# A change to a kernel

A Trainium2 kernel in raw Bass. Each change is traced through the code before it is run; then its result is given, and at the end why.

## The inputs

From the reference program:

~~~python
kernel_name = 'mk_perceiver_d1_seqx_r2_97bf9a'
~~~

The reference program's inputs, by name, type and shape:

~~~text
x: float32 [4, 128, 512]
ctx_1024: float32 [4, 2048, 512]
fside_BxS2_0: float32 [4, 2048]
mask_BxS2_bk0: bool [4, 2048]
L0_xattn_Wq_w: float32 [512, 512]
L0_xattn_Wq_b: float32 [512]
L0_xattn_Wkv_w: float32 [1024, 512]
L0_xattn_Wkv_b: float32 [1024]
L0_xattn_out_w: float32 [512, 512]
L0_xattn_out_b: float32 [512]
L0_attn_Wq: float32 [512, 512]
L0_attn_bq: float32 [512]
L0_attn_Wk: float32 [512, 512]
L0_attn_bk: float32 [512]
L0_attn_Wv: float32 [512, 512]
L0_attn_bv: float32 [512]
L0_attn_Wo: float32 [512, 512]
L0_attn_bo: float32 [512]
L0_ffn_gate_w: float32 [512, 8]
L0_ffn_w1: float32 [8, 512, 2048]
L0_ffn_w2: float32 [8, 2048, 512]
~~~

## The kernel

This version passes the check below. Parts that the changes do not touch are left out, as marked.

~~~python
import math
from contextlib import ExitStack
import concourse.bass as bass
from concourse import mybir
ALU = mybir.AluOpType
ACT = mybir.ActivationFunctionType
AX = mybir.AxisListType
F32 = mybir.dt.float32
F32R = mybir.dt.float32r
BF16 = mybir.dt.bfloat16
I32 = mybir.dt.int32
U8 = mybir.dt.uint8
P = 128
B, T, D = 4, 128, 512
SK = 2048
H, DH = 16, 32
KC = D // P
# ... lines 18 to 20 left out
E, F = 8, 2048
CAP = 2 * T // E
FC = F // P
HALF = D // 2
NQ = F // D
SLOTS = 4
HV = DH + 1
MASKED = 1.0e30
EPS_LN = 1e-5
LO, HI = 1e-7, 1.0 - 1e-7
EXP_LO, EXP_HI = math.exp(LO), math.exp(HI)
SCALE = DH ** -0.5
def decoder_layer(nc, x, ctx_t, key_bias, key_mask, wq, bq, wk, bk, wv, bv, wo, bo,
                  sq, sbq, sk, sbk, sv, sbv, so, sbo, gate, w1, w2, out):
    with ExitStack() as ctx:
        def sb(name, shape, dt=F32):
            return ctx.enter_context(nc.sbuf_tensor(name, shape, dt))
        def sem(name):
            return ctx.enter_context(nc.semaphore(name))
# ... lines 40 to 42 left out
        w_hi = sb("w_hi", [P, SLOTS, KC, D], F32R)
        w_lo = sb("w_lo", [P, SLOTS, KC, D], F32R)
        ctx_hi, ctx_lo = w_hi[:, 0, :, 0:P], w_lo[:, 0, :, 0:P]
        x_s = sb("x_s", [P, B, D])
        norm = sb("norm", [P, B, D])
        gcol = sb("gcol", [P, E])
        qk = sb("qk", [P, 2, B, KC, T])
        qt, kt2 = qk[:, 0], qk[:, 1]
        tr_gate = qt
# ... lines 52 to 54 left out
        sums = sb("sums", [P, H])
        cols = sb("cols", [P, 4, KC])
        gate_s = sb("gate_s", [P, KC, E])
        gate_sum = sb("gate_sum", [P, E])
        ones = sb("ones", [P, P])
        ident = sb("ident", [P, P])
        bias3 = sb("bias3", [P, P], BF16)
        ones3 = sb("ones3", [P, P], BF16)
        mc = sb("mc", [P, H])
        negm = sb("negm", [P, H])
        mdiff = sb("mdiff", [P, H])
# ... lines 66 to 71 stand in the diff
        shift = sb("shift", [P, B])
        table = sb("table", [1, 2 * (NJ + 1) + 2], I32)
        gsm = sb("gsm", [P, 4, B * E])
        gred = sb("gred", [P, 4, B])
        top8 = sb("top8", [B * E, 8])
        slot_t = sb("slot_t", [P, B * E])
        iota_s = sb("iota_s", [P, CAP])
        attention = ExitStack()
        def early(name, shape, dt=F32):
            return attention.enter_context(nc.sbuf_tensor(name, shape, dt))
        tr_hi = early("tr_hi", [P, KC, B * T], F32R)
        tr_lo = early("tr_lo", [P, KC, B * T], F32R)
# ... lines 84 to 86 left out
        q_now = early("q_now", [P, KC, T])
# ... lines 88 to 94 left out
        bo_b = early("bo_b", [P, D])
# ... lines 96 to 118 left out
        back_now = sb("back_now", [P, T], F32R)
# ... lines 120 to 123 left out
        norm_hi, norm_lo = (t[:].rearrange("p k n -> p (k n)").rearrange("p (b n) -> p b n", b=B) for t in (tr_hi, tr_lo))
# ... lines 125 to 131 left out
        back = spare[:, 0:E * T].rearrange("p (e t) -> p e t", e=E)
        ps = ctx.enter_context(nc.psum_tensor("ps", [P, 4, 512], F32))
        pk = ctx.enter_context(nc.psum_tensor("pk", [P, 512], F32))
        pv = ctx.enter_context(nc.psum_tensor("pv", [P, 512], F32))
        po = ctx.enter_context(nc.psum_tensor("po", [P, 2, 512], F32))
        banks = [ps[:, 0], ps[:, 1], ps[:, 2], ps[:, 3], pk[:], pv[:], po[:, 0], po[:, 1]]
# ... lines 138 to 141 left out
        in_mask, in_wk, in_wv, in_bo, in_sb, in_gate, in_cols = (sem(f"in_{n}") for n in (
            "mask", "wk", "wv", "bo", "sb", "gate", "cols"))
        in_wq, in_wo, in_sq, in_sk, in_sv, in_so = (sem(f"in_{n}") for n in ("wq", "wo", "sq", "sk", "sv", "so"))
        att_hi_ok = sem("att_hi_ok"); att_lo_ok = sem("att_lo_ok")
        in_x = [sem(f"in_x{b}") for b in range(B)]
        rows_out = sem("rows_out")
        consts = sem("consts")
        act_ok = sem("act_ok"); place_mm = sem("place_mm")
        pick_ok = sem("pick_ok"); table_mm = sem("table_mm"); table_ok = sem("table_ok"); rows_ok = sem("rows_ok")
        ctx_in = sem("ctx_in"); bias_in = sem("bias_in"); ctx_hi_ok = sem("ctx_hi_ok"); ctx_lo_ok = sem("ctx_lo_ok"); k_mm = sem("k_mm"); v_mm = sem("v_mm")
        k_out = sem("k_out"); v_out = sem("v_out"); s_mm = sem("s_mm"); q_staged = sem("q_staged"); q_first = sem("q_first")
        negm_ok = sem("negm_ok"); mdiff_ok = sem("mdiff_ok"); alpha_ok = sem("alpha_ok"); p_ok = sem("p_ok"); pt_mm = sem("pt_mm")
        pt_dve = sem("pt_dve"); pt_act = sem("pt_act"); pv_mm = sem("pv_mm"); ot_out = sem("ot_out"); bt_mm = sem("bt_mm"); summed = sem("summed")
        loop_dve = sem("loop_dve"); total_ok = sem("total_ok")
        var_ok = sem("var_ok"); rstd_ok = sem("rstd_ok"); shift_ok = sem("shift_ok")
        dchain = sem("dchain"); pchain = sem("pchain")
        normed = [sem(f"normed{i}") for i in range(5)]
        tr_mm = [sem(f"tr_mm{i}") for i in range(5)]
        tr_hi_ok = [sem(f"tr_hi_ok{i}") for i in range(5)]
        tr_lo_ok = [sem(f"tr_lo_ok{i}") for i in range(4)]
# ... lines 162 to 168 stand in the diff
        g_mm = sem("g_mm"); gate_mm = sem("gate_mm"); gate_sum_ok = sem("gate_sum_ok"); g_sub = sem("g_sub"); g_exp = sem("g_exp"); g_ok = sem("g_ok"); pt_g = sem("pt_g")
        slot_ok = sem("slot_ok"); slot_mm = sem("slot_mm"); onehot_ok = sem("onehot_ok"); weighted_ok = sem("weighted_ok")
        xin_mm = sem("xin_mm"); xin_dve = sem("xin_dve"); xin_act = sem("xin_act")
        back_mm = sem("back_mm"); back_ok = sem("back_ok")
        raw_in = [sem(f"raw_in{i}") for i in range(2 * NQ)]
        hi_ok = sem("hi_ok"); lo_ok = sem("lo_ok")
        tile_mm = sem("tile_mm")
        x_now_ok = sem("x_now_ok"); xin_hi_ok = sem("xin_hi_ok"); xin_staged = sem("xin_staged"); back_staged = sem("back_staged")
        gelu_ok = sem("gelu_ok"); ht_mm = sem("ht_mm"); ht_hi_ok = sem("ht_hi_ok"); ht_lo_ok = sem("ht_lo_ok")
        y_ok = sem("y_ok"); y_hi_ok = sem("y_hi_ok"); y_lo_ok = sem("y_lo_ok"); sc_mm = sem("sc_mm")
        rounded_ok = sem("rounded_ok"); summed_up = sem("summed_up"); res_ok = sem("res_ok"); res_pool = sem("res_pool"); stored = sem("stored")
        SPLITS = ((wq_s, 2, in_wq), (wv_s, 1, in_wv), (sv_s, 3, in_sv), (wo_s, 2, in_wo), (sq_s, 1, in_sq), (sk_s, 0, in_sk), (so_s, 1, in_so))
        TURN_BANKS = [[0, 1, 2, 3], [4, 4, 0, 7], [5, 4, 1, 2], [4] * 4, [1, 2, 3, 1]]
        V2_BANKS = [3, 0, 1, 4]
        CROSS_BANKS = [5, 4, 1, 2]
        def turned(i, b):
            return banks[TURN_BANKS[i][b]].rearrange("p (k t) -> p k t", k=KC)
        def sums2(b):
            return banks[7 if b % 2 == 0 else 4]
        OUT_BANKS = [5, 5, 5, 7]
        GATHER_BANKS = [0, 1, 4, 5, 7, 6, 2, 3]
        def gathered(c):
            return banks[GATHER_BANKS[c]].rearrange("p (b e s) -> p b e s", b=2, e=E)
        def xin_part(c):
            return xin[:, c % 4].rearrange("p e (b s) -> p b e s", b=B)[:, 2 * (c // 4):2 * (c // 4) + 2]
        def first_part(tensor, c):
            return tensor[:, c % 4].rearrange("p (b s) -> p b s", b=B)[:, 2 * (c // 4):2 * (c // 4) + 2]
        def by_batch(i):
            return gsm[:, i].rearrange("p (b e) -> p b e", b=B)
        def of_batch(tensor, b):
            return tensor[:, :, b * T:(b + 1) * T]
        def probs2(b, half):
            p = big_a if b % 2 == 0 else big_b
# ... lines 202 to 222 left out
        def _(sp):
            for b in range(B):
                sp.dma_start(x_s[:, b], x[b]).then_inc(in_x[b], 16)
# ... lines 226 to 251 left out
            sp.dma_start(bo_b[:], sbo.partition_broadcast(P)).then_inc(in_sb, 16)
# ... lines 253 to 269 left out
            for half in range(2):
                cols = slice(half * HALF, (half + 1) * HALF)
                for b in range(B):
                    sp.wait_ge((res_pool, res_ok)[half], b + 1)
                    sp.dma_start(out[b][:, cols], x_s[:, b, cols]).then_inc(stored, 16)
            sp.wait_ge(stored, 32 * B)
        @block.gpsimd
        def _(pool):
            g = nc.gpsimd
            def inverse_roots(n):
                for b in range(B):
                    pool.wait_ge(var_ok, n * B + b + 1)
                    g.tensor_tensor(rstd[:, b:b + 1], rstd[:, b:b + 1], minus_half[:, b:b + 1], ALU.pow).then_inc(rstd_ok, 1)
            def shifts(n):
                for b in range(B):
                    pool.wait_ge(var_ok, n * B + b + 1)
                    g.tensor_tensor(rstd[:, b:b + 1], rstd[:, b:b + 1], minus_half[:, b:b + 1], ALU.pow).then_inc(rstd_ok, 1)
                    pool.wait_ge(rstd_ok, n * B + b + 1)
                    g.tensor_tensor(shift[:, b:b + 1], aggr[:, b, 0:1], rstd[:, b:b + 1], ALU.mult).then_inc(shift_ok, 1)
            def rows_lo(b):
                pool.wait_ge(norm_hi_ok, b + 1)
                g.tensor_tensor(norm_lo[:, b], norm[:, b], norm_hi[:, b], ALU.subtract).then_inc(norm_lo_ok, 1)
            g.memset(ident[:], 0.0).then_inc(pchain, 1)
# ... lines 293 to 302 left out
            g.affine_select(out=ident[:], in_=ident[:], compare_op=ALU.not_equal, fill=1.0, base=0,
# ... lines 304 to 312 left out
            g.memset(ones[:], 1.0).then_inc(ones_ok, 1)
            inverse_roots(0)
            pool.wait_ge(in_mask, 32)
            g.tensor_scalar(kb_m[:], mask_s[:], 1.0, MASKED, ALU.subtract, ALU.mult).then_inc(rows_ok, 1)
            pool.wait_ge(rows_ok, 1)
            g.tensor_tensor(kb_m[:], kb_m[:], kb_s[:], ALU.add).then_inc(rows_ok, 1)
            for i in range(3):
                pool.wait_ge(rows_ok, 2 * i + 2)
                g.tensor_copy(kb_3[:, i], kb_m[:]).then_inc(rows_ok, 1)
                if i < 2:
                    pool.wait_ge(rows_ok, 2 * i + 3)
                    g.tensor_tensor(kb_m[:], kb_m[:], kb_3[:, i], ALU.subtract).then_inc(rows_ok, 1)
            last = last_chunk(pool)
            pool.wait_ge(q_out, 4)
            with pool.Fori(1, last + 1) as t:
                b = chunk_b(pool, t)
                pool.wait_ge(s_mm, t + 1)
                g.tensor_copy(q_now[:], qt[:, bass.ds(b, 1)].rearrange("p a k n -> p (a k) n")).then_inc(q_staged, 1)
            shifts(1)
            for i in range(KC):
                g.tensor_copy(spread[:, i].rearrange("p (j d) -> p j d", d=DH),
                              ident[:].rearrange("p (j d) -> p j d", d=DH)[:, :, i:i + 1].broadcast_to([P, STRIPS, DH])).then_inc(spread_ok, 1)
            pool.wait_ge(spread_ok, KC)
            g.memset(of_group, 0.0).then_inc(spread_ok, 1)
            pool.wait_ge(spread_ok, KC + 1)
# ... lines 338 to 344 stand in the diff
                pool.wait_ge(onehot_ok, half + 1)
                g.tensor_tensor(weighted.rearrange("p e b s -> p b e s")[:, now], onehot[:, now],
                                by_batch(3)[:, now].unsqueeze(3).broadcast_to([P, 2, E, CAP]), ALU.mult).then_inc(weighted_ok, 1)
            def stage_input(e):
                pool.wait_ge(tile_mm, e * 8 - 4)
                now = xin[:, :, bass.ds(e, 1)].rearrange("p k a n -> p (k a) n")
                g.tensor_copy(x_now[:], now).then_inc(x_now_ok, 1)
                g.tensor_copy(xin_hi[:], now).then_inc(x_now_ok, 1)
                pool.wait_ge(x_now_ok, e * 2)
                g.tensor_tensor(xin_lo[:], x_now[:], xin_hi[:], ALU.subtract).then_inc(xin_staged, 1)
            def stage_back(e):
# ... lines 356 to 364 left out
            for b in range(B):
                pool.wait_ge(rounded_ok, b + 1)
                g.tensor_tensor(x_s[:, b, 0:HALF], x_s[:, b, 0:HALF], rounded[:, b, 0:HALF], ALU.add).then_inc(res_pool, 1)
        @block.scalar
        def _(act):
            a = nc.scalar
            def split_att(n):
                w, slot, landed = SPLITS[n]
                act.wait_ge(landed, 16)
                a.copy(w_hi[:, slot], w).then_inc(att_hi_ok, 1)
            def transposed(i, b):
                act.wait_ge(tr_mm[i], b + 1)
                a.copy(of_batch(tr_hi, b), turned(i, b)).then_inc(tr_hi_ok[i], 1)
# ... lines 378 to 387 left out
            def turned_out(n):
                act.wait_ge(pv_mm, n)
                a.copy(ot_s[:].rearrange("p k t -> p (k t)"), po[:, 0]).then_inc(ot_out, 1)
            def turned_last(t):
                act.wait_ge(pt_mm, 4 * t + 4)
                a.copy(big_b[:, 3 * KC:4 * KC].rearrange("p h k -> p (h k)"), ps[:, 3]).then_inc(pt_act, 1)
            def turned_second(t):
                act.wait_ge(pt_mm, 4 * t + 2)
                a.copy(big_b[:, KC:2 * KC].rearrange("p h k -> p (h k)"), ps[:, 1]).then_inc(pt_act, 1)
            def normed_cross(b):
                act.wait_ge(shift_ok, b + 1)
                a.activation(norm[:, b], x_s[:, b], ACT.Identity, bias=shift[:, b:b + 1], scale=rstd[:, b:b + 1]).then_inc(normed[2], 1)
# ... lines 400 to 415 left out
            def split_chunk(t):
                act.wait_ge(ctx_in, t * 16 + 16)
                act.wait_ge(v_mm, t + 1)
                a.copy(ctx_hi, ctx_s[:]).then_inc(ctx_hi_ok, 1)
# ... lines 420 to 425 left out
            act.dma_start(bo_b[:], bo.partition_broadcast(P)).then_inc(in_bo, 16)
# ... lines 427 to 457 left out
            transposed(2, 1)
            split_att(4)
            transposed(1, 3)
            normed_cross(2)
            transposed(2, 2)
            normed_cross(3)
            transposed(2, 3)
            split_att(5)
            for c in range(KC):
                act.wait_ge(q2_mm, c + 1)
# ... lines 468 to 476 stand in the diff
                a.activation(kt2[:, :, c], ps[:, c].rearrange("p (b t) -> p b t", b=B), ACT.Identity,
                             bias=cols[:, 3, c:c + 1]).then_inc(q2_act, 1)
                if c == 1:
                    split_first(2, o_mm)
            split_first(0, k2_mm)
            def exps2(b, half):
                act.wait_ge(s2_mm, b + 1)
                if b >= 2:
                    act.wait_ge(pv2_mm, b - 1)
                a.activation(probs2(b, half), ps[:, 2 * half:2 * half + 2].rearrange("p c n -> p (c n)"), ACT.Exp).then_inc(e2_ok, 1)
            def values_copy(b):
                act.wait_ge(pv2_mm, b + 1)
                a.copy(norm[:, b], po[:, 0]).then_inc(ot2_out, 1)
            def attended_hi(b):
                act.wait_ge(ot_ok, b + 1)
                a.copy(of_batch(tr_hi, b), norm[:, b].rearrange("p (k t) -> p k t", k=KC)).then_inc(tr_hi_ok[3], 1)
# ... lines 493 to 498 stand in the diff
            values_copy(0)
            exps2(2, 0)
            exps2(2, 1)
            attended_hi(0)
            values_copy(1)
            exps2(3, 0)
            exps2(3, 1)
            attended_hi(1)
            values_copy(2)
            split_first(3, v2_mm)
            attended_hi(2)
            values_copy(3)
            def normed_rows(b):
                act.wait_ge(shift_ok, B + b + 1)
                a.activation(norm[:, b], x_s[:, b], ACT.Identity, bias=shift[:, b:b + 1], scale=rstd[:, b:b + 1]).then_inc(normed[4], 1)
            def rows_hi(b):
                act.wait_ge(normed[4], b + 1)
                a.copy(norm_hi[:, b], norm[:, b]).then_inc(norm_hi_ok, 1)
            normed_rows(0)
            gate_transposed(0)
            attended_hi(3)
# ... lines 520 to 528 stand in the diff
            act.wait_ge(g_sub, 1)
# ... lines 530 to 536 stand in the diff
            def all_experts(c):
                act.wait_ge(first_lo_ok, c + 1)
                a.copy(xin_part(c), gathered(c)).then_inc(xin_act, 1)
            first_hi(0)
            first_hi(1)
            all_experts(0)
            first_hi(2)
            first_hi(3)
            all_experts(1)
            for c in range(4, 8):
                first_hi(c)
            for c in range(4, 8):
                all_experts(c)
            def split_hi(e, i):
                act.wait_ge(raw_in[i], e * 16 + 16)
                act.wait_ge(tile_mm, e * 8 + (i - SLOTS + 1))
                a.copy(w_hi[:, i % SLOTS], att_w[:, i]).then_inc(hi_ok, 1)
# ... lines 554 to 558 left out
            def transposed_hi(e, q):
                act.wait_ge(ht_mm, e * 4 + (q + 1))
                a.copy(ht_hi[:, q * 4:q * 4 + 4].rearrange("p c n -> p (c n)"), po[:, 1]).then_inc(ht_hi_ok, 1)
            def expert(e, more):
# ... lines 563 to 581 left out
                a.copy(y_hi[:], y_s[:]).then_inc(y_hi_ok, 1)
            def last_half(half):
                cols = slice(half * HALF, (half + 1) * HALF)
# ... lines 585 to 587 left out
                a.copy(y_hi[:, cols], y_s[:, cols]).then_inc(y_hi_ok, 1)
                for b in range(B):
                    act.wait_ge(summed_up, half * B + b + 1)
                    a.copy(rounded[:, b, cols], ps[:, b, cols]).then_inc(rounded_ok, 1)
# ... lines 592 to 598 left out
        def _(dve):
            v = nc.vector
            links = [0]
            def link(ins):
                ins.then_inc(dchain, 1)
                links[0] += 1
                dve.wait_ge(dchain, links[0])
            def statistics(b, negate=False):
                link(v.bn_stats(stats[:, b], x_s[:, b]))
                link(v.bn_aggr(aggr[:, b], stats[:, b]))
                if negate:
                    negated_mean(b)
                v.tensor_scalar(rstd[:, b:b + 1], aggr[:, b, 1:2], EPS_LN, None, ALU.add).then_inc(var_ok, 1)
            def negated_mean(b):
                link(v.tensor_scalar(aggr[:, b, 0:1], aggr[:, b, 0:1], -1.0, None, ALU.mult))
            def normed_batch(i, b):
                dve.wait_ge(rstd_ok, (i and B) + i // 4 * B + b + 1)
                v.tensor_scalar(norm[:, b], x_s[:, b], aggr[:, b, 0:1], rstd[:, b:b + 1],
                                ALU.subtract, ALU.mult).then_inc(normed[i], 1)
            def transposed(i, b):
                dve.wait_ge(tr_hi_ok[i], b + 1)
                v.tensor_tensor(of_batch(tr_lo, b), turned(i, b), of_batch(tr_hi, b), ALU.subtract).then_inc(tr_lo_ok[i], 1)
            def split_att(n):
                w, slot, _ = SPLITS[n]
                dve.wait_ge(att_hi_ok, n + 1)
                v.tensor_tensor(w_lo[:, slot], w, w_hi[:, slot], ALU.subtract).then_inc(att_lo_ok, 1)
# ... lines 625 to 627 left out
            link(v.tensor_scalar(idx[:, 2:3], idx[:, 0:1], float(NCH), None, ALU.is_ge))
            for b in range(2, B):
                link(v.scalar_tensor_tensor(idx[:, 2:3], idx[:, 0:1], float(b * NCH), idx[:, 2:3], ALU.is_ge, ALU.add))
            link(v.scalar_tensor_tensor(idx[:, 1:2], idx[:, 2:3], -float(NCH), idx[:, 0:1], ALU.mult, ALU.add))
            link(v.tensor_scalar(idx[:, 6:7], idx[:, 1:2], float(NCH - 1), None, ALU.is_equal))
            dve.wait_ge(in_mask, 32)
            link(v.tensor_reduce(idx[:, 3:4], mask_s[:], AX.X, ALU.max))
# ... lines 635 to 641 left out
            link(v.tensor_copy(idx[:, 4:5], pv[0:NJ, 0:1]))
# ... lines 643 to 648 left out
            for i in range(2):
                v.tensor_scalar(table[:, n_at + i:n_at + i + 1], pv[0:1, n_at:n_at + 1], -1.0 - i, None, ALU.add).then_inc(table_ok, 1)
# ... lines 651 to 657 left out
            def v_evacuate(t):
                dve.wait_ge(v_mm, t + 2)
                v.tensor_tensor(v_s[:, 0].rearrange("p (j g) d -> p j g d", j=STRIPS)[:, :, :, 0:DH],
                                heads(pv[:]), heads(bv_b[:]), ALU.add).then_inc(v_out, 1)
            def split_chunk(t):
                dve.wait_ge(ctx_hi_ok, t + 1)
                v.tensor_tensor(ctx_lo, ctx_s[:], ctx_hi, ALU.subtract).then_inc(ctx_lo_ok, 1)
            def k_evacuate(t):
                dve.wait_ge(k_mm, t + 1)
                v.tensor_tensor(kt_s[:], pk[:].rearrange("p (g k) -> p g k", g=KC),
                                cols[:, 1].unsqueeze(2).broadcast_to([P, KC, P]), ALU.add).then_inc(k_out, 1)
# ... lines 669 to 672 left out
            def queries(c):
                dve.wait_ge(q_mm, c + 1)
                v.tensor_scalar(q_now[:, c], ps[:, c, 0:T], cols[:, 0, c:c + 1], SCALE, ALU.add, ALU.mult).then_inc(q_first, 1)
                v.tensor_scalar(qt[:, :, c], ps[:, c].rearrange("p (b t) -> p b t", b=B), cols[:, 0, c:c + 1],
                                SCALE, ALU.add, ALU.mult).then_inc(q_out, 1)
            queries(0)
            dve.wait_ge(in_bo, 16)
            for b in range(B):
                ins = v.tensor_tensor(x_s[:, b], x_s[:, b], bo_b[:], ALU.add)
            link(ins)
# ... lines 683 to 696 left out
            def maximum(t, nm, half):
                dve.wait_ge(s_mm, t + 2)
                hs = slice(8 * half, 8 * half + 8)
# ... lines 700 to 703 left out
            def moved_maxima(t, nm):
                dve.wait_ge(negm_ok, 2 * t + 2)
                v.tensor_tensor(mdiff[:], negm[:], nm, ALU.subtract).then_inc(mdiff_ok, 1)
# ... lines 707 to 716 left out
            def add_values(t, n):
# ... lines 718 to 720 left out
                v.tensor_tensor(st, st, po[:, 1], ALU.add).then_inc(summed, 1)
            def add_sums(t):
# ... lines 723 to 726 left out
                v.tensor_tensor(row, row, sums[:], ALU.add).then_inc(total_ok, 1)
            def reciprocals(first, end):
                now = slice(first, end)
                link(v.tensor_scalar(norm_c[:, now], neg_max[:, now], 0.1 * MASKED, None, ALU.is_lt))
                link(v.tensor_tensor(total[:, now], norm_c[:, now], total[:, now], ALU.mult))
                link(v.reciprocal(total[:, now], total[:, now]))
                link(v.tensor_tensor(norm_c[:, now], norm_c[:, now], total[:, now], ALU.mult))
            def attended(b):
                v.tensor_tensor(natural(norm[:, b]), natural(state[:, b]), by_head(norm_c[:, b]), ALU.mult).then_inc(normed[1], 1)
# ... lines 736 to 764 left out
            def cross_output(b):
                dve.wait_ge(o_mm, b + 1)
                ins = v.tensor_tensor(x_s[:, b], x_s[:, b], banks[CROSS_BANKS[b]], ALU.add)
# ... lines 768 to 803 left out
            def values_out(b):
                dst = v_s[:, b].rearrange("p (j g) d -> p j g d", j=STRIPS)[:, :, :, 0:DH]
                dve.wait_ge(v2_mm, b + 1)
                link(v.tensor_tensor(dst, heads(banks[V2_BANKS[b]]), heads(bv_b[:]), ALU.add))
                v.tensor_scalar(dst, dst, LO, HI, ALU.max, ALU.min).then_inc(v2_out, 1)
# ... lines 809 to 814 left out
            for c in range(KC):
                dve.wait_ge(q2_act, c + 1)
                link(v.tensor_scalar(qt[:, :, c], qt[:, :, c], SCALE, LO, ALU.mult, ALU.max))
                v.tensor_scalar(qt[:, :, c], qt[:, :, c], HI, None, ALU.min).then_inc(q2_out, 1)
            def split_first(n, i):
                dve.wait_ge(hi_ok, n + 1)
                v.tensor_tensor(w_lo[:, i], att_w[:, i], w_hi[:, i], ALU.subtract).then_inc(lo_ok, 1)
            split_att(6)
            for c in range(KC):
                dve.wait_ge(q2_act, KC + c + 1)
                v.tensor_scalar(kt2[:, :, c], kt2[:, :, c], LO, HI, ALU.max, ALU.min).then_inc(k2_out, 1)
                if c == 1:
                    split_first(0, 2)
# ... lines 828 to 835 left out
            def normalise(b):
                dve.wait_ge(inv_mm, b + 1)
                dve.wait_ge(ot2_out, b + 1)
                v.tensor_tensor(norm[:, b], norm[:, b], sums2(b), ALU.mult).then_inc(pv2_out, 1)
                dve.wait_ge(pv2_out, b + 1)
                v.tensor_scalar(norm[:, b], norm[:, b], LO, HI, ALU.max, ALU.min).then_inc(ot_ok, 1)
            def attended_lo(b):
                dve.wait_ge(tr_hi_ok[3], b + 1)
                v.tensor_tensor(of_batch(tr_lo, b), norm[:, b].rearrange("p (k t) -> p k t", k=KC),
                                of_batch(tr_hi, b), ALU.subtract).then_inc(tr_lo_ok[3], 1)
            def self_bias(b):
                dve.wait_ge(o2_mm, b + 1)
                link(v.tensor_tensor(norm[:, b], banks[OUT_BANKS[b]], bo_b[:], ALU.add))
                v.tensor_scalar(norm[:, b], norm[:, b], LO, HI, ALU.max, ALU.min).then_inc(o2_out, 1)
# ... lines 850 to 855 stand in the diff
            clamp_probs(0, 0)
            clamp_probs(0, 1)
            dve.wait_ge(gate_mm, 1)
            v.tensor_copy(gate_sum[:], gate_total).then_inc(gate_sum_ok, 1)
            values_out(B - 1)
            split_first(1, 0)
            inverse_sums(0)
            clamp_probs(1, 0)
            clamp_probs(1, 1)
            normalise(0)
            clamp_probs(2, 0)
# ... lines 867 to 873 left out
            clamp_probs(3, 1)
            self_bias(0)
            normalise(2)
            self_residual(0)
            inverse_sums(3)
            attended_lo(2)
            gate_statistics(0)
            self_bias(1)
            normalise(3)
            self_residual(1)
            attended_lo(3)
# ... lines 885 to 894 stand in the diff
            dve.wait_ge(g_mm, B - 1)
            dve.wait_ge(gate_sum_ok, 1)
            for b in range(B - 1):
                centred_logits(b)
            link(centred_logits(B - 1))
            dve.wait_ge(rstd_ok, 3 * B)
            def wide(row):
                return row.unsqueeze(2).broadcast_to([P, B, E])
            link(v.tensor_tensor(by_batch(0), by_batch(0), wide(rstd[:]), ALU.mult))
            link(v.tensor_reduce(gred[:, 0], by_batch(0), AX.X, ALU.max))
            v.tensor_tensor(by_batch(1), by_batch(0), wide(gred[:, 0]), ALU.subtract).then_inc(g_sub, 1)
            link(v.memset(chosen[:, 2], 0.0))
            dve.wait_ge(g_exp, 1)
            link(v.tensor_reduce(gred[:, 1], by_batch(2), AX.X, ALU.add))
            link(v.reciprocal(gred[:, 2], gred[:, 1]))
            v.tensor_tensor(by_batch(3), by_batch(2), wide(gred[:, 2]), ALU.mult).then_inc(g_ok, 1)
            dve.wait_ge(pt_g, 1)
            link(v.tensor_copy(prob_t, pv[0:B * E, 0:T]))
            src = prob_t
            for r in range(CAP // 8):
                link(v.max(top8[:], src))
                link(v.match_replace(work[:, r % 2], top8[:], src, -1.0))
                src = work[:, r % 2]
# ... lines 918 to 923 stand in the diff
                now, rows = slice(2 * half, 2 * half + 2), slice(half * 2 * E, (half + 1) * 2 * E)
                v.tensor_tensor(onehot[:, now].rearrange("p b e s -> p (b e) s"), slot_t[:, rows].unsqueeze(2).broadcast_to([P, 2 * E, CAP]),
                                iota_s[:].unsqueeze(1).broadcast_to([P, 2 * E, CAP]), ALU.is_equal).then_inc(onehot_ok, 1)
            def first_lo(c):
                dve.wait_ge(first_hi_ok, c + 1)
                v.tensor_tensor(first_part(xin_lo, c), gathered(c)[:, :, 0], first_part(xin_hi, c), ALU.subtract).then_inc(first_lo_ok, 1)
            def all_experts(c):
                v.tensor_copy(xin_part(c), gathered(c)).then_inc(xin_dve, 1)
            first_lo(0)
            first_lo(1)
            first_lo(2)
# ... lines 935 to 940 left out
            split_first(3, 1)
            for i in range(2):
                dve.wait_ge(back_mm, i + 1)
                v.tensor_reduce(gcol[:, 4 * i:4 * i + 4], ps[:, i].rearrange("p (e t) -> p e t", e=4), AX.X, ALU.add).then_inc(back_ok, 1)
                v.tensor_scalar(back[:, 4 * i:4 * i + 4].rearrange("p e t -> p (e t)"), ps[:, i], 0.0, None, ALU.is_gt).then_inc(back_ok, 1)
            split_first(2, 3)
            def split_lo(e, i):
                dve.wait_ge(hi_ok, e * 8 + (i + 1))
                v.tensor_tensor(w_lo[:, i % SLOTS], att_w[:, i], w_hi[:, i % SLOTS], ALU.subtract).then_inc(lo_ok, 1)
            def transposed_lo(e, q):
                dve.wait_ge(ht_hi_ok, e * 4 + (q + 1))
                part = slice(q * 4, q * 4 + 4)
                v.tensor_tensor(ht_lo[:, part].rearrange("p c n -> p (c n)"), po[:, 1],
                                ht_hi[:, part].rearrange("p c n -> p (c n)"), ALU.subtract).then_inc(ht_lo_ok, 1)
            def expert(e, more):
# ... lines 956 to 970 left out
                v.tensor_tensor(y_lo[:], y_s[:], y_hi[:], ALU.subtract).then_inc(y_lo_ok, 1)
            def last_half(half):
                cols = slice(half * HALF, (half + 1) * HALF)
                dve.wait_ge(tile_mm, E * 8 - 3 + half)
                dve.wait_ge(y_lo_ok, E - 1)
                v.tensor_scalar(y_s[:, cols], (po[:, 0], pk)[half][:, 0:HALF], gcol[:, E - 1:E], None, ALU.mult).then_inc(y_ok, 1)
                dve.wait_ge(y_hi_ok, E + half)
                v.tensor_tensor(y_lo[:, cols], y_s[:, cols], y_hi[:, cols], ALU.subtract).then_inc(y_lo_ok, 1)
# ... lines 979 to 984 left out
            for b in range(B):
                dve.wait_ge(rounded_ok, B + b + 1)
                v.tensor_tensor(x_s[:, b, HALF:D], x_s[:, b, HALF:D], rounded[:, b, HALF:D], ALU.add).then_inc(res_ok, 1)
        @block.tensor
        def _(pe):
# ... lines 990 to 998 left out
            def v_project(t, k):
# ... lines 1000 to 1003 left out
                for c, w in ((ctx_hi, w_hi), (ctx_hi, w_lo), (ctx_lo, w_hi)):
                    ins = mm(pv[:], c[:, k], w[:, 1, k], start=k == 0 and c is ctx_hi and w is w_hi,
# ... lines 1006 to 1008 left out
            def turn_batch(i, b):
                pe.wait_ge(normed[i], b + 1)
                for k in range(KC):
                    ins = nc.tensor.transpose(turned(i, b)[:, k], norm[:, b, k * P:(k + 1) * P], ident[:])
                ins.then_inc(tr_mm[i], 1)
            def product(dst, pairs):
                for n, (l, r) in enumerate(pairs):
                    ins = mm(dst, l, r, start=n == 0, stop=n == len(pairs) - 1, skip_group_check=True)
                return ins
            def project_t(slot, dst, done):
                for g in range(KC):
                    cols_g = slice(g * P, (g + 1) * P)
                    product(dst[g], [(w[:, slot, k, cols_g], t[:, k]) for k in range(KC)
                                     for w, t in ((w_hi, tr_hi), (w_lo, tr_hi), (w_hi, tr_lo))]).then_inc(done, 1)
            def project_half(slot, dst, half, done):
                now = slice(half * 2 * T, (half + 1) * 2 * T)
                for g in range(KC):
                    cols_g = slice(g * P, (g + 1) * P)
                    ins = product(dst[g][:, now], [(w[:, slot, k, cols_g], t[:, k, now]) for k in range(KC)
                                                   for w, t in ((w_hi, tr_hi), (w_lo, tr_hi), (w_hi, tr_lo))])
                    if half:
                        ins.then_inc(done, 1)
            def project(slot, b, dst, done):
                now = slice(b * T, (b + 1) * T)
                product(dst, [(t[:, k, now], w[:, slot, k]) for k in range(KC)
                              for w, t in ((w_hi, tr_hi), (w_lo, tr_hi), (w_hi, tr_lo))]).then_inc(done, 1)
# ... lines 1035 to 1044 left out
            def scores(t):
# ... lines 1046 to 1054 left out
                for c in range(STRIPS):
                    r = slice(c * DH, (c + 1) * DH)
                    mm(ps[:, c].rearrange("p (g k) -> p g k", g=KC), ones3[r], bias3[r].unsqueeze(1).broadcast_to([DH, KC, P]),
                       start=True, stop=False, skip_group_check=True)
                for g in range(KC):
                    for c in range(STRIPS):
                        r = slice(c * DH, (c + 1) * DH)
                        ins = mm(ps[:, c, g * P:(g + 1) * P], q_now[r, g], kt_s[r, g], start=False, stop=True, skip_group_check=True)
                ins.then_inc(s_mm, 1)
            def turn_probs(t, c):
                pe.wait_ge(p_ok, t * 4 + (c + 1))
                for g in range(KC):
                    ins = nc.tensor.transpose(ps[:, c, g * P:(g + 1) * P], big_a[:, c * KC + g], ident[:])
# ... lines 1068 to 1080 left out
            def turn_values(n):
                pe.wait_ge(ot_out, n)
                for g in range(KC):
                    ins = nc.tensor.transpose(po[:, 1, g * P:(g + 1) * P], ot_s[:, g], ident[:])
# ... lines 1085 to 1107 left out
            project_t(2, banks[0:4], q_mm)
# ... lines 1109 to 1117 left out
            def cross_project(b):
                pe.wait_ge(tr_lo_ok[1], b + 1)
                project(2, b, banks[CROSS_BANKS[b]], o_mm)
            def values_project(b):
                pe.wait_ge(tr_lo_ok[2], b + 1)
                project(3, b, banks[V2_BANKS[b]], v2_mm)
# ... lines 1124 to 1146 left out
            project_half(1, banks[4:8], 0, q2_mm)
# ... lines 1148 to 1150 left out
            project_half(1, banks[4:8], 1, q2_mm)
            pe.wait_ge(v2_out, B - 1)
            pe.wait_ge(att_lo_ok, 6)
            project_t(0, banks[0:4], k2_mm)
            def scores2(b):
# ... lines 1156 to 1160 left out
                for g in range(KC):
                    for c in range(STRIPS):
                        r = slice(c * DH, (c + 1) * DH)
                        ins = mm(ps[:, c, g * P:(g + 1) * P], kt2[r, b, g], qt[r, b, g], start=True, stop=True, skip_group_check=True)
                ins.then_inc(s2_mm, 1)
            def values2(b):
                if b == 0:
                    pe.wait_ge(v2_out, B - 1)
                    pe.wait_ge(spread_ok, 1 + 2 * KC)
                else:
                    pe.wait_ge(ot2_out, b)
# ... lines 1172 to 1186 left out
                pe.wait_ge(inv_ok, b + 1)
                for g in range(KC):
                    ins = mm(sums2(b)[:, g * P:(g + 1) * P], spread[:, g], row_sums, start=True, stop=True, skip_group_check=True)
                ins.then_inc(inv_mm, 1)
            def out_project(b):
                if b == 0:
                    pe.wait_ge(gate_sum_ok, 1)
                pe.wait_ge(tr_lo_ok[3], b + 1)
                pe.wait_ge(att_lo_ok, 7)
                if b in (1, 2):
# ... lines 1197 to 1208 stand in the diff
                ins.then_inc(tr_mm[4], 1)
            def gate_columns():
                pe.wait_ge(ones_ok, 1)
                for k in range(KC):
                    ins = mm(gate_total, ones[:], gate_s[:, k], start=k == 0, stop=k == KC - 1)
                ins.then_inc(gate_mm, 1)
            def keep_busy(n, bank):
                for i in range(n):
                    mm(banks[bank], w_hi[:, 2, 0, 0:P], w_hi[:, 2, 1], start=True, stop=True, skip_group_check=True)
            def gate_project(b):
                pe.wait_ge(tr_hi_ok[4], b + 1)
# ... lines 1220 to 1225 stand in the diff
            pe.wait_ge(q2_act, 2)
            gate_columns()
            scores2(0)
            pe.wait_ge(q2_act, 1)
            values_project(3)
            scores2(1)
            values2(0)
            scores2(2)
            spread_inverse(0)
            values2(1)
# ... lines 1236 to 1242 left out
            spread_inverse(3)
            turn_gate(0)
            out_project(2)
            out_project(3)
            turn_gate(1)
            turn_gate(2)
            gate_project(0)
            turn_gate(3)
            gate_project(1)
            gate_project(2)
# ... lines 1253 to 1262 stand in the diff
            for c in range(8):
# ... lines 1264 to 1270 stand in the diff
                        ins = mm(banks[GATHER_BANKS[c]][:, (b % 2) * E * CAP:(b % 2 + 1) * E * CAP], part[:, b, k * P:(k + 1) * P],
                                 onehot[:, b].rearrange("p e s -> p (e s)"), start=part is norm_hi, stop=part is norm_lo,
                                 skip_group_check=True)
                ins.then_inc(xin_mm, 1)
            pe.wait_ge(weighted_ok, 2)
            pe.wait_ge(xin_act, 2)
            for e in range(E):
                ins = nc.tensor.transpose(ps[:, e // 4, (e % 4) * T:(e % 4 + 1) * T], weighted[:, e].rearrange("p b s -> p (b s)"), ident[:])
                if e % 4 == 3:
                    ins.then_inc(back_mm, 1)
            def passes(dst, left_hi, left_lo, slot, q, start, cols=slice(0, D)):
                terms = [(l[:, c], r[:, slot, c - q, cols]) for c in range(q, q + KC)
                         for l, r in ((left_hi, w_hi), (left_hi, w_lo), (left_lo, w_hi))]
# ... lines 1284 to 1286 left out
            def hidden(e, q):
                if isinstance(e, int) and e == 0:
                    if q == 0:
                        pe.wait_ge(first_lo_ok, 8)
# ... lines 1291 to 1298 left out
            def turn(e, q):
# ... lines 1300 to 1304 left out
                for c in range(KC):
                    ins = nc.tensor.transpose(po[:, 1, c * P:(c + 1) * P], h_s[:, q % 2, c * P:(c + 1) * P], ident[:])
# ... lines 1307 to 1313 left out
            def scatter(e):
# ... lines 1315 to 1317 left out
                for y in (y_hi, y_lo):
                    for b in range(B):
                        r = slice(b * CAP, (b + 1) * CAP)
                        ins = mm(ps[:, b], back_now[r], y[r], start=first and y is y_hi, stop=False, skip_group_check=True)
                ins.then_inc(sc_mm, 1)
            def last_scatter(half):
                cols = slice(half * HALF, (half + 1) * HALF)
# ... lines 1325 to 1328 left out
                for b in range(B):
                    r = slice(b * CAP, (b + 1) * CAP)
                    mm(ps[:, b, cols], back_now[r], y_hi[r, cols], start=False, stop=False, skip_group_check=True)
                    mm(ps[:, b, cols], back_now[r], y_lo[r, cols], start=False, stop=False, skip_group_check=True).then_inc(summed_up, 1)
            def last_out(half, q):
# ... lines 1334 to 1336 left out
                ins = passes((po[:, 0], pk)[half][:, 0:HALF], ht_hi, ht_lo, q % SLOTS, q * KC, q == 0,
                             slice(half * HALF, (half + 1) * HALF))
                if q == NQ - 1:
                    ins.then_inc(tile_mm, 1)
            def last_expert(e, before):
# ... lines 1342 to 1349 left out
                last_out(0, 0)
                last_out(1, 0)
                turn(e, 3)
                for q in range(1, NQ):
                    last_out(0, q)
                last_out(1, 1)
                last_out(1, 2)
                last_scatter(0)
                last_out(1, 3)
# ... lines 1359 to 1380 left out
def kernel(**inputs):
# ... lines 1382 to 1385 left out
    def columns(v):
        return v.reshape(KC, P).T
    kv_w, kv_b = a["L0_xattn_Wkv_w"], a["L0_xattn_Wkv_b"]
    laid = {
# ... lines 1390 to 1393 left out
        "wq": a["L0_xattn_Wq_w"].T, "bq": columns(a["L0_xattn_Wq_b"]),
        "wk": kv_w[:D].T, "bk": columns(kv_b[:D]),
        "wv": kv_w[D:].T, "bv": kv_b[D:],
        "wo": a["L0_xattn_out_w"].T, "bo": a["L0_xattn_out_b"],
        "sq": a["L0_attn_Wq"].T, "sbq": columns(a["L0_attn_bq"]),
        "sk": a["L0_attn_Wk"].T, "sbk": columns(a["L0_attn_bk"]),
        "sv": a["L0_attn_Wv"].T, "sbv": a["L0_attn_bv"],
        "so": a["L0_attn_Wo"].T, "sbo": a["L0_attn_bo"],
# ... lines 1402 to 1409 left out
    args.append(nc.dram_tensor("out", (B, T, D), F32, kind="ExternalOutput").ap())
# ... lines 1411 to 1413 left out
~~~

## The check

Each version is built for the chip and then run in the instruction-level simulator with its race detector on. The run must end, and the outputs must be finite and agree with the reference within bounds. A version can fail by a data race, a semaphore race, a deadlock, NaN or inf, wrong values, a read of memory that it has not written, or a refusal by the build. The simulator fills memory that was never written with NaN and refuses most reads of bytes that still belong to an earlier tile. The race detector takes semaphore waits and drains, with what follows from them, as order. Queue order serves between TensorE's matmuls and transposes, except in the row-tile case below; on another engine it does not order a compute instruction's write after an earlier compute instruction's read, whatever the distance. It also counts as data races, when nothing orders them, two engines on one PSUM bank and 32-partition quadrant, reads included; two matmuls from different row tiles of one tiling mode into one bank and quadrant; and two Pool instructions in which different Q7 cores both read or both write the same 16 partitions, the cores being counted from each operand's start partition. A wait on an engine's compute instruction covers its earlier compute instructions. Most reads of SBUF or PSUM bytes last written under another tensor's name are refused, padding included.

## Change 1, to the kernel above

~~~diff
--- before.py
+++ after.py
@@ -66,6 +66,7 @@
         alpha = sb("alpha", [P, H])
         norm_c = sb("norm_c", [P, B, H])
         stats = sb("stats", [P, B, 6])
+        stats_last = sb("stats_last", [P, 2, 6])
         aggr = sb("aggr", [P, B, 2])
         rstd = sb("rstd", [P, B])
         minus_half = sb("minus_half", [P, B])
@@ -162,7 +163,7 @@
         q_mm = sem("q_mm"); q_out = sem("q_out")
         o_mm = sem("o_mm"); o_out = sem("o_out")
         q2_mm = sem("q2_mm"); k2_mm = sem("k2_mm"); v2_mm = sem("v2_mm")
-        norm_hi_ok = sem("norm_hi_ok"); norm_lo_ok = sem("norm_lo_ok"); ones_ok = sem("ones_ok"); resid_ok = sem("resid_ok"); first_hi_ok = sem("first_hi_ok"); first_lo_ok = sem("first_lo_ok");  spread_ok = sem("spread_ok")
+        norm_hi_ok = sem("norm_hi_ok"); norm_lo_ok = sem("norm_lo_ok"); last_lo_ok = sem("last_lo_ok"); last_mm = sem("last_mm"); last_out = sem("last_out"); last_resid = sem("last_resid"); ones_ok = sem("ones_ok"); resid_ok = sem("resid_ok"); first_hi_ok = sem("first_hi_ok"); first_lo_ok = sem("first_lo_ok");  spread_ok = sem("spread_ok")
         q2_act = sem("q2_act"); q2_out = sem("q2_out"); k2_out = sem("k2_out"); v2_out = sem("v2_out")
         s2_mm = sem("s2_mm"); e2_ok = sem("e2_ok"); p2_ok = sem("p2_ok"); pv2_mm = sem("pv2_mm"); pv2_out = sem("pv2_out"); ot2_out = sem("ot2_out"); inv_ok = sem("inv_ok"); inv_mm = sem("inv_mm"); ot_ok = sem("ot_ok")
         o2_mm = sem("o2_mm"); o2_out = sem("o2_out")
@@ -338,7 +339,8 @@
             for i in range(KC):
                 g.memset(of_group[:, i].rearrange("p (m i) -> p m i", i=KC)[:, :, i:i + 1], 1.0).then_inc(spread_ok, 1)
             shifts(2)
-            for b in range(B):
+            pool.wait_ge(g_ok, 1)
+            for b in range(B - 1):
                 rows_lo(b)
             for half in range(2):
                 now = slice(2 * half, 2 * half + 2)
@@ -468,9 +470,9 @@
                 a.activation(qt[:, :, c], banks[4 + c].rearrange("p (b t) -> p b t", b=B), ACT.Identity,
                              bias=cols[:, 2, c:c + 1]).then_inc(q2_act, 1)
             split_att(6)
-            def split_first(i, used):
+            def split_first(i, used, count=KC):
                 act.wait_ge(raw_in[i], 16)
-                act.wait_ge(used, KC)
+                act.wait_ge(used, count)
                 a.copy(w_hi[:, i], att_w[:, i]).then_inc(hi_ok, 1)
             for c in range(KC):
                 act.wait_ge(k2_mm, c + 1)
@@ -493,6 +495,10 @@
             def gate_transposed(b):
                 act.wait_ge(tr_mm[4], b + 1)
                 a.copy(tr_gate[:, b], turned(4, b)).then_inc(tr_hi_ok[4], 1)
+            def gate_transposed_last(half):
+                ks = slice(2 * half, 2 * half + 2)
+                act.wait_ge(tr_mm[4], B + half)
+                a.copy(tr_gate[:, B - 1, ks], turned(4, B - 1)[:, ks]).then_inc(tr_hi_ok[4], 1)
             for b in range(2):
                 for half in range(2):
                     exps2(b, half)
@@ -520,9 +526,11 @@
             normed_rows(1)
             gate_transposed(1)
             gate_transposed(2)
-            act.wait_ge(o2_mm, B)
+            gate_transposed_last(0)
+            gate_transposed_last(1)
+            act.wait_ge(o2_mm, B - 1)
+            act.wait_ge(last_mm, 2)
             rows_hi(0)
-            gate_transposed(3)
             rows_hi(1)
             normed_rows(2)
             normed_rows(3)
@@ -530,7 +538,7 @@
             a.activation(gsm[:, 2], gsm[:, 1], ACT.Exp).then_inc(g_exp, 1)
             for b in range(2, B):
                 rows_hi(b)
-            split_first(1, o2_mm)
+            split_first(1, last_mm, 2)
             def first_hi(c):
                 act.wait_ge(xin_mm, c + 1)
                 a.copy(first_part(xin_hi, c), gathered(c)[:, :, 0]).then_inc(first_hi_ok, 1)
@@ -850,6 +858,23 @@
             def self_residual(b):
                 dve.wait_ge(o2_out, b + 1)
                 v.tensor_tensor(x_s[:, b], x_s[:, b], norm[:, b], ALU.add).then_inc(resid_ok, 1)
+            def last_output(half):
+                now = slice(half * HALF, (half + 1) * HALF)
+                dve.wait_ge(last_mm, half + 1)
+                v.tensor_tensor(norm[:, B - 1, now], banks[OUT_BANKS[B - 1]][:, now], bo_b[:, now], ALU.add).then_inc(last_out, 1)
+                dve.wait_ge(last_out, 2 * half + 1)
+                v.tensor_scalar(norm[:, B - 1, now], norm[:, B - 1, now], LO, HI, ALU.max, ALU.min).then_inc(last_out, 1)
+                dve.wait_ge(last_out, 2 * half + 2)
+                v.tensor_tensor(x_s[:, B - 1, now], x_s[:, B - 1, now], norm[:, B - 1, now], ALU.add).then_inc(last_resid, 1)
+            def last_statistics():
+                b = B - 1
+                for half in range(2):
+                    dve.wait_ge(last_resid, half + 1)
+                    ins = v.bn_stats(stats_last[:, half], x_s[:, b, half * HALF:(half + 1) * HALF])
+                link(ins)
+                link(v.bn_aggr(aggr[:, b], stats_last[:].rearrange("p h s -> p (h s)")))
+                negated_mean(b)
+                v.tensor_scalar(rstd[:, b:b + 1], aggr[:, b, 1:2], EPS_LN, None, ALU.add).then_inc(var_ok, 1)
             def gate_statistics(b):
                 dve.wait_ge(resid_ok, b + 1)
                 statistics(b, True)
@@ -885,10 +910,10 @@
             gate_statistics(1)
             self_bias(2)
             self_residual(2)
-            self_bias(3)
-            self_residual(3)
+            last_output(0)
+            last_output(1)
             gate_statistics(2)
-            gate_statistics(3)
+            last_statistics()
             def centred_logits(b):
                 dve.wait_ge(g_mm, b + 1)
                 return v.scalar_tensor_tensor(gsm[:, 0, b * E:(b + 1) * E], gate_sum[:], aggr[:, b, 0:1], logits_of(b), ALU.mult, ALU.add)
@@ -918,6 +943,8 @@
             link(v.tensor_scalar(chosen[:, 0], src, 0.0, None, ALU.is_lt))
             link(v.tensor_tensor_scan(chosen[:, 1], chosen[:, 0], chosen[:, 2], 0.0, ALU.add, ALU.add))
             v.tensor_tensor(chosen[:, 2], chosen[:, 0], chosen[:, 1], ALU.mult).then_inc(slot_ok, 1)
+            dve.wait_ge(norm_hi_ok, B)
+            v.tensor_tensor(norm_lo[:, B - 1], norm[:, B - 1], norm_hi[:, B - 1], ALU.subtract).then_inc(last_lo_ok, 1)
             dve.wait_ge(slot_mm, 1)
             link(v.tensor_copy(slot_t[:], pk[:, 0:B * E]))
             for half in range(2):
@@ -1197,12 +1224,24 @@
                     pe.wait_ge(o2_out, b)
                 if b == B - 1:
                     pe.wait_ge(ot_ok, B - 1)
+                    now = slice(b * T, (b + 1) * T)
+                    for half in range(2):
+                        cols_h = slice(half * HALF, (half + 1) * HALF)
+                        product(banks[OUT_BANKS[b]][:, cols_h], [(t[:, k, now], w[:, 1, k, cols_h]) for k in range(KC)
+                                                                 for w, t in ((w_hi, tr_hi), (w_lo, tr_hi), (w_hi, tr_lo))]).then_inc(last_mm, 1)
+                    return
                 project(1, b, banks[OUT_BANKS[b]], o2_mm)
             def turn_gate(b):
                 if b == 0:
                     pe.wait_ge(e2_ok, 2 * B)
                 if b == B - 1:
-                    pe.wait_ge(tr_hi_ok[4], 1)
+                    pe.wait_ge(tr_hi_ok[4], 2)
+                    for half in range(2):
+                        pe.wait_ge(last_resid, half + 1)
+                        for k in (2 * half, 2 * half + 1):
+                            ins = nc.tensor.transpose(turned(4, b)[:, k], x_s[:, b, k * P:(k + 1) * P], ident[:])
+                        ins.then_inc(tr_mm[4], 1)
+                    return
                 pe.wait_ge(resid_ok, b + 1)
                 for k in range(KC):
                     ins = nc.tensor.transpose(turned(4, b)[:, k], x_s[:, b, k * P:(k + 1) * P], ident[:])
@@ -1220,6 +1259,8 @@
                 if b == B - 1:
                     pe.wait_ge(ot2_out, B)
                 for k in range(KC):
+                    if b == B - 1 and k == 2:
+                        pe.wait_ge(tr_hi_ok[4], B + 1)
                     ins = mm(logits_of(b), tr_gate[:, b, k], gate_s[:, k], start=k == 0, stop=k == KC - 1)
                 ins.then_inc(g_mm, 1)
             pe.wait_ge(in_gate, 16)
@@ -1253,10 +1294,10 @@
             gate_project(3)
             pe.wait_ge(hi_ok, 1)
             pe.wait_ge(ot_ok, B)
-            keep_busy(5, 4)
+            keep_busy(6, 4)
             pe.wait_ge(g_ok, 1)
             nc.tensor.transpose(pv[0:B * E, 0:T], gsm[:, 3], ident[:]).then_inc(pt_g, 1)
-            keep_busy(13, 7)
+            keep_busy(10, 7)
             pe.wait_ge(slot_ok, 1)
             nc.tensor.transpose(pk[:, 0:B * E], chosen[:, 2], ident[0:B * E, 0:B * E]).then_inc(slot_mm, 1)
             keep_busy(3, 7)
@@ -1264,7 +1305,9 @@
                 k, pair = c % 4, c // 4
                 if k == 0:
                     pe.wait_ge(onehot_ok, pair + 1)
-                    pe.wait_ge(norm_lo_ok, 2 * pair + 2)
+                    pe.wait_ge(norm_lo_ok, 2 + pair)
+                    if pair:
+                        pe.wait_ge(last_lo_ok, 1)
                     pe.wait_ge(norm_hi_ok, B)
                 for b in (2 * pair, 2 * pair + 1):
                     for part in (norm_hi, norm_lo):
~~~

### Trace

1. Hunks in order.
   - `stats_last` [P,2,6] is added.
   - Semaphores `last_lo_ok`, `last_mm`, `last_out`, `last_resid` are added.
   - Pool waits `g_ok` 1 and runs `rows_lo` for batches 0 to 2 only.
   - ACT `split_first` takes a `count`.
   - `gate_transposed_last(half)` is added on ACT and reads two of the four k slices of `turned(4, 3)`.
   - ACT order changes: both last halves come first, then waits on `o2_mm` 3 and `last_mm` 2, then `rows_hi`.
   - `split_first(1, last_mm, 2)` replaces the `o2_mm` form.
   - DVE gains `last_output(half)` and `last_statistics()`, which replace `self_bias(3)`, `self_residual(3)` and `gate_statistics(3)`.
   - DVE makes `norm_lo[:, 3]` and raises `last_lo_ok`.
   - PE `out_project(3)` becomes two column halves with `last_mm`.
   - PE `turn_gate(3)` becomes two halves on `last_resid` with `tr_mm[4]`.
   - `gate_project(3)` waits `tr_hi_ok[4]` 5 at k == 2.
   - `keep_busy` counts change.
   - The gather waits on `norm_lo_ok` 2+pair and on `last_lo_ok`.

2. `stats_last`: `bn_stats` writes [P,6] per half, from 256 columns each. Only the second is linked, but a wait on an engine's compute instruction covers its earlier compute instructions, so `bn_aggr` reads both halves written. The view `p h s -> p (h s)` is 12 contiguous elements, two groups of six with equal counts. Every byte is written before its read. `stats_last` is 48 bytes per partition.

3. Names: `last_out` is a semaphore in the outer scope, and the tensor block also defines `def last_out(half, q)`. That function is local to the PE block. DVE's `last_output` sees the semaphore, and the PE block uses only `last_mm`, `last_resid` and `last_lo_ok` from the new set. No clash follows.

4. Pool's wait on `g_ok` 1: could it close a cycle? `g_ok` comes from DVE after `g_exp`. ACT gives that after `normed_rows(3)`, which needs `shift_ok` 8 from `shifts(2)`. Pool issues `shifts(2)` before the new wait. DVE's chain to `g_ok` needs `rstd_ok` and `g_mm`, neither of which follows `rows_lo`. There is no cycle.

5. ACT order and counts. `gate_transposed_last(0)` waits `tr_mm[4]` >= 4 and `(1)` waits >= 5. PE raises it by batches 0, 1, 2 to 3, then to 4 and 5. ACT raises `tr_hi_ok[4]` to 3, 4, 5. `gate_project(3)` waits 4, then `B + 1` = 5 before k == 2. `turn_gate(3)` waits `tr_hi_ok[4]` 2, so bank 1 has been read by `gate_transposed(0)` before it is reused. `last_resid` reaches 2 from DVE, whose `last_output` calls precede `gate_statistics(2)`. `o2_mm` now ends at 3, and the printed waits on it ask at most 3. Lines that are left out may wait on it as well; no guess is made.

6. PE `out_project(3)`, b = 3, `OUT_BANKS[3]` = 7, and `banks[7]` is `po[:, 1]`: 512 fp32, one 2 KiB bank. Half 0 writes columns 0 to 255 with 12 matmuls, the last raising `last_mm` to 1. Half 1 then writes columns 256 to 511 of that bank with 12 more matmuls, raising it to 2. Its first matmul has `start=True`. The Trainium skill's PSUM page says this clears the bits of the whole bank and not the data, so half 0's finished sums survive. Values are therefore sound.

7. The reader of bank 7: DVE `last_output(0)` does `dve.wait_ge(last_mm, half + 1)`, that is >= 1, then `v.tensor_tensor(norm[:, B - 1, now], banks[OUT_BANKS[B - 1]][:, now], ...)`, a read of `po[:, 1]` columns 0 to 255 on all 128 partitions. Is this read ordered against PE's half 1? In the loop `for half in range(2)` there is no `pe.wait_ge` between the two `product` calls, so half 1 waits for nothing from DVE. In the other direction, DVE asks only for value 1, which half 0 alone meets.

8. Could an earlier DVE wait cover half 1? Before `last_output(0)` DVE runs `self_bias(2)`, waiting `o2_mm` 3, and `self_residual(2)`. Both lie behind `out_project(2)`, before `out_project(3)` on PE. `attended_lo(3)` feeds PE rather than waiting on it. No printed wait on `last_mm` 2 precedes the read; it comes only in `last_output(1)`. So DVE reads columns 0 to 255 while PE writes columns 256 to 511 of one bank, in the same quadrants, with nothing between. The Trainium skill's PSUM page states that a TensorE write and a VectorE read at disjoint columns of one bank and quadrant collide, and the check counts the pair as a data race. The old code waited `o2_mm` 4, raised after the whole bank was written.

9. The same question for `turn_gate(3)`. `TURN_BANKS[4][3]` = 1, so `turned(4, 3)` is `ps[:, 1]`. Half 0 transposes k = 0, 1 and raises `tr_mm[4]` to 4. Half 1 waits only `last_resid` 2, from DVE, then transposes k = 2, 3 into `ps[:, 1]`. ACT's `gate_transposed_last(0)` waits 4 and reads `turned(4, 3)[:, 0:2]` from that bank. PE does not wait for `tr_hi_ok[4]` 4 before half 1. This is a second unordered pair, ScalarE read against TensorE write on one bank.

10. `norm[:, 3]`: `last_output` writes it after `last_mm`. That follows `tr_lo_ok[3]` 4, hence `attended_hi(3)` and `attended_lo(3)`, its last readers. ACT's `normed_rows(3)` writes it after `shift_ok` 8, behind `var_ok`, which DVE raises after `last_output`. This is ordered. The three DVE links inside `last_output` use counts 1, 2 then 3, 4, matching its waits `2 * half + 1` and `2 * half + 2`.

11. `norm_lo[:, 3]` aliases `tr_lo`. DVE writes it after `norm_hi_ok` 4, which ACT raises after waiting `last_mm` 2, so PE's reads of `tr_lo` are over. The gather's pair 1 waits `last_lo_ok` 1 and `norm_lo_ok` 3. Pair 0 waits 2. Counts meet the three Pool rows.

12. `keep_busy(10, 7)` follows `g_ok`, which is later on DVE than both `last_output` reads of bank 7. `keep_busy(6, 4)` follows `ot_ok` 4, behind `normalise(3)`'s read of bank 4. Both are ordered.

13. Weighing: no deadlock, wrong value or unwritten read follows from the printed lines. Two PSUM bank overlaps remain. The first met is DVE's `last_output(0)` on bank 7 against PE's second half of `out_project(3)`; the second is ACT on bank 1. Neither has an ordering wait in either direction, so the detector should report a data race on any schedule. The forecast is B.

Verdict before the run: it fails with a data race (chance of passing: 4 in 100).

### Result

The version failed with a data race.

~~~text
PsumBankConflict: PSUM bank conflict (core 0): DVE READ(po) and the earlier PE WRITE(po) both use PSUM bank 7, partitions 0-31, and nothing orders them: the earlier instruction is PE instruction #1540 and engine DVE is only synchronized with PE instructions through #1528.
Prior Instruction I-3294 :  PE Matmult out=[dt.float32@po_set+768:[[1024, 128], [1, 256]]] in=[dt.float32r@w_hi_set+3840:[[8192, 128], [1, 256]], dt.float32r@tr_lo_set+1920:[[2048, 128], [1, 128]]] start_tensor_calc=False stop_tensor_calc=True tile_size=(128, 128) tile_position=(0, 0)  update:S[last_mm]++1
Current Instruction I-1852 : DVE TensorTensor wait:S[last_mm]>=1 out=[dt.float32@norm_set+1536:[[2048, 128], [1, 256]]] in=[dt.float32@po_set+512:[[1024, 128], [1, 256]], dt.float32@bo_b_set:[[512, 128], [1, 256]]] op=AluOpType.add  update:S[last_out]++1
~~~

## Trying a fix

Steps 6 to 8 found this: `po` bank 7, DVE waiting `last_mm` >= 1, PE #1540 past the covered #1528. Step 9 found bank 1's twin. DVE must wait for both products, and PE must wait for ACT's first read; waits need no bank whose left-out users are unknown.

~~~diff
--- before.py
+++ after.py
@@ -861,5 +861,5 @@
             def last_output(half):
                 now = slice(half * HALF, (half + 1) * HALF)
-                dve.wait_ge(last_mm, half + 1)
+                dve.wait_ge(last_mm, 2)
                 v.tensor_tensor(norm[:, B - 1, now], banks[OUT_BANKS[B - 1]][:, now], bo_b[:, now], ALU.add).then_inc(last_out, 1)
                 dve.wait_ge(last_out, 2 * half + 1)
@@ -1239,4 +1239,6 @@
                     for half in range(2):
                         pe.wait_ge(last_resid, half + 1)
+                        if half:
+                            pe.wait_ge(tr_hi_ok[4], B)
                         for k in (2 * half, 2 * half + 1):
                             ins = nc.tensor.transpose(turned(4, b)[:, k], x_s[:, b, k * P:(k + 1) * P], ident[:])
~~~

Both `last_output` reads now follow both products on bank 7. PE's second pair of transposes on bank 1 follows `gate_transposed_last(0)`, which raises `tr_hi_ok[4]` from 3 to 4 and needs only `tr_mm[4]` 4, so no cycle forms. The halves of residual, transposes and statistics stay. The remaining risk is a fault in left-out lines, such as an old wait for `o2_mm` 4; it weighs little. Chance of passing: 86 in 100.

The patched version passed the check.

The run confirms that the build, the raised wait, the added wait and the left-out lines pass together; the patched version was not run on a chip. Neither hunk was tested alone. The patch cures both overlaps. It gives up the overlap of `last_output(0)` with PE's second product, and of ACT's first half copy with PE's second transposes. A separate free bank for each second half would keep them. "needs only `tr_mm[4]` 4" holds for the call's own wait; ACT's earlier calls come first too.

## Why change 1 failed

The deciding rule is in the Trainium skill's PSUM page and the check's text: two engines may not be unordered on one bank and 32-partition quadrant. Before the change, bank 7 had one signal after the whole product, and bank 1 one `tr_mm[4]` signal after all four transposes.

A chip would be harmed if the accesses overlap in time: the page measures `PSUM_COLLISION` and wrong read data for a TensorE write against a VectorE read. That overlap on a chip was not run.

The trace in hindsight. Steps 6 to 8 decided it, and they hold. Step 10 miscounts the links: each `last_output` call raises `last_out` twice and waits on it twice, and its third instruction raises `last_resid`. The counts 1 to 4 that it gives are right.

Step 9's second overlap, ACT reading `ps[:, 1]` while PE transposes half 1 into it, stands in the failing code, but the message does not name it. The patched version orders it along with the first, so the run does not show whether the check would have reported it. Step 5 left open whether unprinted lines wait on `o2_mm`. The patched version keeps the `o2_mm` change, so its pass shows no unseen wait stuck on a fourth increment.

To carry over. When one PSUM bank's product or transpose is split into column halves so that a reader can start after the first, check that the writer of the second half is ordered against that reader or uses another bank, since disjoint columns do not separate them.
